# A change to a kernel

A Trainium2 kernel in raw Bass. Each change is traced through the code before it is run; then its result is given, and at the end why.

## The inputs

From the reference program:

~~~python
kernel_name = 'mk_macaron_d1_jaxref_r8_813a41'
~~~

The reference program's inputs, by name, type and shape:

~~~text
L0_attn_x: float32 [16, 512, 128]
L0_attn_Wq: float32 [128, 128]
L0_attn_bq: float32 [128]
L0_attn_Wk: float32 [128, 128]
L0_attn_bk: float32 [128]
L0_attn_Wv: float32 [128, 128]
L0_attn_bv: float32 [128]
L0_attn_Wo: float32 [128, 128]
L0_attn_bo: float32 [128]
L0_attn_head_mask: float32 [16]
L0_ffn_gate_w: float32 [8, 128]
L0_ffn_w_gate: float32 [8, 128, 176]
L0_ffn_w_up: float32 [8, 128, 176]
L0_ffn_w_down: float32 [8, 176, 128]
L0_ffn_sw_gate: float32 [128, 352]
L0_ffn_sw_up: float32 [128, 352]
L0_ffn_sw_down: float32 [352, 128]
~~~

## The kernel

This version passes the check below. Parts that the changes do not touch are left out, as marked.

~~~python
import concourse.bass as bass
from concourse import mybir
from contextlib import ExitStack
F32 = mybir.dt.float32
F32R = mybir.dt.float32r
BF16 = mybir.dt.bfloat16
ALU = mybir.AluOpType
ACT = mybir.ActivationFunctionType
AX = mybir.AxisListType
P = 128
D = 128
E, F, FS = 8, 176, 352
ROUTED, HID = E * F, E * F + FS
TILES = -(-HID // P)
RTILES = ROUTED // P
S = 512
NT = S // P
NB = 16
HEAD = 4
PARTS = 3
# ... lines 21 to 24 left out
PRODUCTS = ((0, 0), (0, 1), (1, 0))
# ... lines 26 to 30 left out
X_USES = ("m1", "o3", "norm", "out", "m2", "o0", "v", "x", "m3", "o1", "q", "k", "m0", "o2")
EPS = 1e-5
# ... lines 33 to 37 left out
class Turn:
    def __init__(self, j, k):
        self.j, self.k, self.par = j, k, k % 2
    def count(self, per, more=0):
        const = self.k * per + more
        return const if isinstance(self.j, int) else self.j * (2 * per) + const
    def half(self, per, more=0):
        const = (self.k // 2) * per + more
        return const if isinstance(self.j, int) else self.j * per + const
    def step(self, n):
        return Turn(self.j, self.k + n)
    def of(self, dram):
        return dram[self.k] if isinstance(self.j, int) else dram[self.j * 2 + self.k]
def need(eng, sem, value):
    if isinstance(value, int) and value <= 0:
        return
    eng.wait_ge(sem, value)
# ... lines 55 to 62 left out
def setup(nc, dram, w):
    with ExitStack() as ctx:
        sb = lambda name, shape: ctx.enter_context(nc.sbuf_tensor(name, shape, F32))
        sem = lambda name: ctx.enter_context(nc.semaphore(name))
        gate, up = sb("gate_full", [P, HID]), sb("up_full", [P, HID])
# ... lines 68 to 74 stand in the diff
        pool_filled = sem("pool_filled")
        block = ctx.enter_context(nc.Block())
        full_rows = HID // P * P
        last = width(TILES - 1)
        splits = [(gate_loaded, 32, gate[:], w.gate[0][:], w.gate[1][:]),
                  (up_loaded, 32, up[:], w.up[0][:], w.up[1][:]),
                  (down_loaded, 48, down[:, 0:TILES - 1, :], w.down[0][:, 0:TILES - 1, :], w.down[1][:, 0:TILES - 1, :]),
                  (down_loaded, 48, down[0:last, TILES - 1, :], w.down[0][0:last, TILES - 1, :],
                   w.down[1][0:last, TILES - 1, :]),
                  (qk_loaded, 32, wq[:], w.wq[0][:], w.wq[1][:]),
                  (qk_loaded, 32, wk[:], w.wk[0][:], w.wk[1][:])]
        @block.sync
# ... lines 87 to 94 stand in the diff
            sp.dma_start(w.gate_w[:], dram["gate_w_t"]).then_inc(attn_loaded, 16)
            sp.dma_start(w.rank[:], dram["rank"]).then_inc(attn_loaded, 16)
            sp.dma_start(w.wv[:], dram["wv_t"]).then_inc(attn_loaded, 16)
            sp.dma_start(wo[:], dram["wo_t"]).then_inc(attn_loaded, 16)
            sp.dma_start(mask_rows[:], dram["head_mask"].rearrange("(p a) -> p a", a=1)).then_inc(attn_loaded, 16)
            sp.dma_start(w.bq[:], dram["bq"].rearrange("(p a) -> p a", a=1)).then_inc(attn_loaded, 16)
            sp.dma_start(w.bk[:], dram["bk"].rearrange("(p a) -> p a", a=1)).then_inc(attn_loaded, 16)
            for dst, name in ((w.bv, "bv"), (w.bo, "bo")):
                sp.dma_start(dst[:], dram[name].rearrange("(a n) -> a n", a=1)
                             .to_broadcast([P, dram[name].shape[0]])).then_inc(attn_loaded, 16)
            sp.wait_ge(attn_loaded, 16 * 9)
# ... lines 106 to 112 stand in the diff
                          ).then_inc(down_loaded, 16)
            act.dma_start(down[0:last, TILES - 1, :], dram["sw_down"][full_rows - ROUTED:FS, :]
                          ).then_inc(down_loaded, 16)
            act.dma_start(w.ident[:], dram["identity"]).then_inc(consts_loaded, 16)
            act.dma_start(selector[:], dram["selector"]).then_inc(consts_loaded, 16)
            for loaded, value, full, high, _ in splits:
                act.wait_ge(loaded, value)
                nc.scalar.activation(high, full, ACT.Copy).then_inc(high_done, 1)
# ... lines 121 to 128 left out
        def _(dve):
            nc.vector.memset(w.minus_half[:], -0.5)
            nc.vector.memset(w.selector[:], 0.0).then_inc(selector_cleared, 1)
            for n, (_, _, full, high, low) in enumerate(splits):
                dve.wait_ge(high_done, n + 1)
                nc.vector.tensor_tensor(low, full, high.bitcast(F32), ALU.subtract).then_inc(low_done, 1)
# ... lines 135 to 142 left out
class NormBuffers:
    def __init__(self, sb):
        self.stats = sb("stats", [P, NT, 6])
        self.mean_sum, self.mean_diff, self.m2 = sb("mean_sum", [P, NT]), sb("mean_diff", [P, NT]), sb("m2", [P, NT])
        self.mean, self.diff2, self.var_within = sb("mean", [P, NT]), sb("diff2", [P, NT]), sb("var_within", [P, NT])
        self.var_eps, self.rstd = sb("var_eps", [P, NT]), sb("rstd", [P, NT])
def normalisation(nc, dve, x_in, xn, n, x_in_loaded, stats_done, var_ready, rstd_ready, normed, xn_turned):
    V = nc.vector
    STEPS = 3
    def norm_stats(b):
        dve.wait_ge(x_in_loaded[b.par], b.half(16, 16))
        for t in range(NT):
            last = V.bn_stats(n.stats[:, t, :], x_in[b.par][:, t, :])
        last.then_inc(stats_done, 1)
    def norm_var(b):
        even_mean, even_m2, odd_mean, odd_m2 = (n.stats[:, :, i] for i in (1, 2, 4, 5))
        dve.wait_ge(stats_done, b.count(STEPS, 1))
        V.tensor_tensor(n.mean_sum[:], even_mean, odd_mean, ALU.add)
        V.tensor_tensor(n.mean_diff[:], even_mean, odd_mean, ALU.subtract)
        V.tensor_tensor(n.m2[:], even_m2, odd_m2, ALU.add).then_inc(stats_done, 1)
        dve.wait_ge(stats_done, b.count(STEPS, 2))
        V.tensor_scalar(n.mean[:], n.mean_sum[:], 0.5, None, ALU.mult)
        V.scalar_tensor_tensor(n.diff2[:], n.mean_diff[:], 0.25, n.mean_diff[:], ALU.mult, ALU.mult)
        V.tensor_scalar(n.var_within[:], n.m2[:], 1.0 / D, EPS, ALU.mult, ALU.add).then_inc(stats_done, 1)
        dve.wait_ge(stats_done, b.count(STEPS, 3))
        need(dve, rstd_ready, b.count(1))
        V.tensor_tensor(n.var_eps[:], n.diff2[:], n.var_within[:], ALU.add).then_inc(var_ready, 1)
    def norm_apply(b):
        dve.wait_ge(rstd_ready, b.count(1, 1))
        need(dve, xn_turned, b.count(1))
        for t in range(NT):
            last = V.tensor_scalar(xn[:, t, :], x_in[b.par][:, t, :], n.mean[:, t:t + 1],
                                   n.rstd[:, t:t + 1], ALU.subtract, ALU.mult)
        last.then_inc(normed, 1)
    return norm_stats, norm_var, norm_apply
def statistics(nc, dve, x_in, n, x_in_loaded, stats_done, var_ready, applied, steps_applied):
    V = nc.vector
    STEPS = 3
    def norm_stats(b):
        dve.wait_ge(x_in_loaded[b.par], b.half(16, 16))
        for t in range(NT):
            last = V.bn_stats(n.stats[:, t, :], x_in[b.par][:, t, :])
        last.then_inc(stats_done, 1)
    def norm_var(b):
        even_mean, even_m2, odd_mean, odd_m2 = (n.stats[:, :, i] for i in (1, 2, 4, 5))
        dve.wait_ge(stats_done, b.count(STEPS, 1))
        V.tensor_tensor(n.mean_sum[:], even_mean, odd_mean, ALU.add)
        V.tensor_tensor(n.mean_diff[:], even_mean, odd_mean, ALU.subtract)
        V.tensor_tensor(n.m2[:], even_m2, odd_m2, ALU.add).then_inc(stats_done, 1)
        dve.wait_ge(stats_done, b.count(STEPS, 2))
        need(dve, applied, b.count(steps_applied))
        V.tensor_scalar(n.mean[:], n.mean_sum[:], 0.5, None, ALU.mult)
        V.scalar_tensor_tensor(n.diff2[:], n.mean_diff[:], 0.25, n.mean_diff[:], ALU.mult, ALU.mult)
        V.tensor_scalar(n.var_within[:], n.m2[:], 1.0 / D, EPS, ALU.mult, ALU.add).then_inc(stats_done, 1)
        dve.wait_ge(stats_done, b.count(STEPS, 3))
        V.tensor_tensor(n.var_eps[:], n.diff2[:], n.var_within[:], ALU.add).then_inc(var_ready, 1)
    return norm_stats, norm_var
# ... lines 200 to 205 stand in the diff
        sem = lambda n: ctx.enter_context(nc.semaphore(f"{name}_{n}"))
        pair = lambda make, n, *a: [make(f"{n}{i}", *a) for i in range(2)]
# ... lines 208 to 224 stand in the diff
        hid_high = [sb(f"hid_high{i}", [P, S], F32R) for i in range(RING)]
        hid_low = [sb(f"hid_low{i}", [P, S], F32R) for i in range(RING)]
        yt = sb("yt", [P, S])
        p_gate, p_up = pair(pb, "p_gate"), pair(pb, "p_up")
        p_spread = pb("p_spread")
        p_y = pair(pb, "p_y")
        p_prep = pb("p_prep")
# ... lines 232 to 237 stand in the diff
        route_step = sem("route_step")
        combine_turned, combine_copied = sem("combine_turned"), sem("combine_copied")
        gate_ready, up_ready, spread_ready = sem("gate_ready"), sem("up_ready"), sem("spread_ready")
        silu_ready, gated_ready, weighted_ready = sem("silu_ready"), sem("gated_ready"), sem("weighted_ready")
        high_ready, low_ready, down_done = sem("high_ready"), sem("low_ready"), sem("down_done")
        y_copied, y_turned, out_ready = sem("y_copied"), sem("y_turned"), sem("out_ready")
        ROUTE_PARTS = (2, 3, 3, 3, 4, 3, 4, 4)
# ... lines 245 to 250 stand in the diff
        @block.sync
        def _(sp):
            def load_in(b):
# ... lines 254 to 261 stand in the diff
                    store(b.step(-1))
            def store(b):
# ... lines 264 to 269 stand in the diff
                sp.wait_ge(stored[par], 16 * NB // 2)
        @block.tensor
        def _(pe):
            def three(out, weights, high, low, start, stop):
                nc.tensor.matmul(out, weights[0], high, start=start, stop=False)
                nc.tensor.matmul(out, weights[1], high, start=False, stop=False)
# ... lines 276 to 295 stand in the diff
            def gate_up(b, f):
                n, cols = width(f), slice(f * P, f * P + width(f))
                need(pe, silu_ready, b.count(TILES, f - 1))
                three(p_gate[f % 2][0:n, :], [g[:, cols] for g in w.gate], xt_high[b.par][:], xt_low[b.par][:],
                      True, True).then_inc(gate_ready, 1)
# ... lines 301 to 311 stand in the diff
                pe.wait_ge(low_ready, b.count(TILES, f + 1))
                if f == 0:
                    need(pe, out_ready, b.count(1, -1))
                three(p_y[b.par][:], [d[0:n, f, :] for d in w.down], hid_high[s][0:n, :], hid_low[s][0:n, :],
                      f == 0, f == TILES - 1).then_inc(down_done, 1)
            def final_transpose(b):
                pe.wait_ge(y_copied, b.count(1, 1))
                for t in range(NT):
                    last = nc.tensor.transpose(p_y[b.par][:, t * P:(t + 1) * P], yt[:, t * P:(t + 1) * P], w.ident[:])
                last.then_inc(y_turned, 1)
            def batch(b, first, last):
# ... lines 323 to 348 stand in the diff
                down(end, f)
# ... lines 350 to 372 stand in the diff
                need(act, gated_ready, b.count(TILES, f - 1))
                nc.scalar.activation(silu[f % 2][0:n, :], p_gate[f % 2][0:n, :], ACT.Silu).then_inc(silu_ready, 1)
            def high_tile(b, f):
                n, s = width(f), slot(b, f)
                if f < RTILES:
                    act.wait_ge(weighted_ready, b.count(RTILES, f + 1))
                else:
                    act.wait_ge(gated_ready, b.count(TILES, f + 1))
                need(act, down_done, b.count(TILES, f + 1 - RING))
                nc.scalar.activation(hid_high[s][0:n, :], hidden[s][0:n, :], ACT.Copy).then_inc(high_ready, 1)
            def y_copy(b):
                act.wait_ge(down_done, b.count(TILES, TILES))
                need(act, y_turned, b.count(1))
                nc.scalar.activation(yt[:], p_y[b.par][:], ACT.Copy).then_inc(y_copied, 1)
# ... lines 387 to 422 stand in the diff
                pool.wait_ge(high_ready, b.count(TILES, f + 1))
                nc.gpsimd.tensor_tensor(hid_low[s][0:n, :], hidden[s][0:n, :],
                                        hid_high[s][0:n, :].bitcast(F32), ALU.subtract).then_inc(low_ready, 1)
            def batch(b, first, last):
                for f in range(TILES):
                    if f > 0:
# ... lines 429 to 480 stand in the diff
                                                ALU.add, ALU.mult))
                    step(V.tensor_reduce(one["total"][:], small["exps"][:], AX.X, ALU.add))
                if part == 5:
                    step(V.reciprocal(one["total_inv"][:], one["total"][:]))
# ... lines 485 to 488 left out
                if part == 6:
                    step(V.tensor_reduce(one["sum2"][:], small["picked"][:], AX.X, ALU.add))
                    step(V.tensor_scalar(one["sum2_eps"][:], one["sum2"][:], TOPK_EPS, None, ALU.add))
                    step(V.reciprocal(one["sum2_inv"][:], one["sum2_eps"][:]))
# ... lines 493 to 499 stand in the diff
                    step(V.tensor_tensor(parts[2], rest[:], parts[1], ALU.subtract))
            def gated_tile(b, f):
                n, s = width(f), slot(b, f)
                dve.wait_ge(silu_ready, b.count(TILES, f + 1))
                dve.wait_ge(up_ready, b.count(TILES, f + 1))
                if f < RTILES:
                    out = gated[f % 2]
                else:
                    need(dve, low_ready, b.count(TILES, f + 1 - RING))
                    out = hidden[s]
# ... lines 510 to 516 stand in the diff
                dve.wait_ge(y_turned, b.count(1, 1))
                dve.wait_ge(x_res_loaded[b.par], b.half(16, 16))
                need(dve, stored[b.par], b.half(16))
                V.scalar_tensor_tensor(x_out[b.par][:], p_y[b.par][:].rearrange("p (t d) -> p t d", d=D), 0.5,
                                       x_res[b.par][:], ALU.mult, ALU.add).then_inc(out_ready, 1)
            def batch(b, first, last):
                for f in range(TILES):
                    if 0 < f <= RTILES:
                        weighted_tile(b, f - 1)
# ... lines 526 to 544 stand in the diff
            residual(Turn(0, NB - 1))
def attention(nc, w, src, dst):
    UNITS = NQ * NT
    AHEAD = 8
# ... lines 549 to 553 left out
    with ExitStack() as ctx:
        sb = lambda n, shape, dt=F32: ctx.enter_context(nc.sbuf_tensor(f"attn_{n}", shape, dt))
        pb = lambda n, shape=(P, S): ctx.enter_context(nc.psum_tensor(f"attn_{n}", list(shape), F32))
        sem = lambda n: ctx.enter_context(nc.semaphore(f"attn_{n}"))
        pair = lambda make, n, *a: [make(f"{n}{i}", *a) for i in range(2)]
        x_in = pair(sb, "x_in", [P, NT, D])
# ... lines 560 to 562 left out
        centred, xn = sb("centred", [P, NT, D]), sb("xn", [P, NT, D])
        xt, xt_high, xt_low = sb("xt", [P, S]), sb("xt_high", [P, S], F32R), sb("xt_low", [P, S], F32R)
        norm = NormBuffers(sb)
# ... lines 566 to 581 left out
        x_in_loaded, x_res_loaded, stored = pair(sem, "x_in_loaded"), pair(sem, "x_res_loaded"), pair(sem, "stored")
        stats_done, var_ready, norm_step = sem("stats_done"), sem("var_ready"), sem("norm_step")
        xt_high_ready, xt_low_ready = sem("xt_high_ready"), sem("xt_low_ready")
        high_ready, low_ready = ({o: sem(f"{o}_{n}_ready") for o in "qk"} for n in ("high", "low"))
        packed = pair(sem, "packed")
        max_tile, max_read, max_split = sem("max_tile"), sem("max_read"), sem("max_split")
        max_packed = pair(sem, "max_packed")
        exp_tile, exp_ready, pv_done = sem("exp_tile"), sem("exp_ready"), sem("pv_done")
        o_copied, sums_inverted = sem("o_copied"), sem("sums_inverted")
        x_bank_filled, x_bank_drained = sem("x_bank_filled"), sem("x_bank_drained")
        bias_ready = sem("bias_ready")
# ... lines 593 to 599 left out
        def uses(b, name):
            at = X_USES.index(name)
# ... lines 602 to 605 left out
        def _(sp):
            def load_in(b):
                need(sp, norm_step, b.count(NORM_STEPS, -NORM_STEPS))
                sp.dma_start(x_in[b.par][:], b.of(src_b)).then_inc(x_in_loaded[b.par], 16)
# ... lines 610 to 615 left out
            def pack_block(b, o, c):
                part = PRODUCTS[c][o == "k"]
# ... lines 618 to 649 left out
            begin, end = Turn(0, 0), Turn(0, NB - 1)
# ... lines 651 to 661 left out
        def _(pe):
# ... lines 663 to 790 left out
            begin, end = Turn(0, 0), Turn(0, NB - 1)
# ... lines 792 to 810 left out
        def _(act):
# ... lines 812 to 837 left out
            def copy_o(b, g, turned):
                act.wait_ge(pv_done, b.count(UNITS, (g + 1) * NT))
                need(act, x_bank_filled, turned)
                nc.scalar.activation(o_raw[g % 2][:], p_o[:], ACT.Copy).then_inc(o_copied, 1)
            def copy_ot(n):
                act.wait_ge(x_bank_filled, n + 1)
                nc.scalar.activation(ot[:], p_x[:], ACT.Copy).then_inc(x_bank_drained, 1)
# ... lines 845 to 883 left out
            begin, end = Turn(0, 0), Turn(0, NB - 1)
            for n in range(2):
                b, at = begin.step(n), (0, 4)[n]
# ... lines 887 to 897 left out
        def _(pool):
            G = nc.gpsimd
            def normalise_x(b, turned):
                per_row = lambda a: a[:].unsqueeze(2).to_broadcast([P, NT, D])
# ... lines 902 to 908 stand in the diff
            def x_rest(b):
                pool.wait_ge(xt_high_ready, b.count(1, 1))
                G.tensor_tensor(xt_low[:], xt[:], xt_high[:].bitcast(F32), ALU.subtract).then_inc(xt_low_ready, 1)
            def operand_low(b, o):
# ... lines 913 to 915 left out
            def split_max(b, g, turned):
# ... lines 917 to 919 left out
                G.tensor_tensor(out[:, :, 0, :], neg_max[g % 2][:], w.zeros[:], ALU.add).then_inc(max_split, 1)
# ... lines 921 to 923 left out
            def add_bias(b, drained):
                pool.wait_ge(x_res_loaded[b.par], b.half(16, 16))
                need(pool, x_bank_drained, drained)
                G.tensor_tensor(x_bias[:], x_res[b.par][:], w.bo[:].unsqueeze(1).to_broadcast([P, NT, D]),
                                ALU.add).then_inc(bias_ready, 1)
# ... lines 929 to 943 left out
            begin = Turn(0, 0)
# ... lines 945 to 953 left out
        def _(dve):
            V = nc.vector
            norm_stats, norm_var = statistics(nc, dve, x_in, norm, x_in_loaded, stats_done, var_ready,
# ... lines 957 to 966 left out
            def copy_values(b, n):
                dve.wait_ge(x_bank_filled, n + 1)
                need(dve, pv_done, b.count(UNITS, -UNITS))
                V.tensor_tensor(values[b.par][:, :, :, 0:HD],
                                p_x[:].rearrange("p (t h d) -> p t h d", t=NT, d=HD),
                                w.bv[:].rearrange("p (h d) -> p h d", d=HD).unsqueeze(1)
                                .to_broadcast([P, NT, HEADS, HD]), ALU.add).then_inc(x_bank_drained, 1)
            def normalise(b, g, n):
# ... lines 975 to 979 left out
                V.tensor_tensor(out, quads[:, :, :, 0:HD], sums_inv[:].unsqueeze(3)
                                .to_broadcast([P, NT, QUAD, HD]), ALU.mult).then_inc(x_bank_drained, 1)
            def residual(b, n):
# ... lines 983 to 985 left out
                V.tensor_tensor(x_out[b.par][:], p_x[:].rearrange("p (t d) -> p t d", d=D), x_bias[:],
                                ALU.add).then_inc(x_bank_drained, 1)
# ... lines 988 to 1015 left out
            begin, end = Turn(0, 0), Turn(0, NB - 1)
# ... lines 1017 to 1026 left out
class Weights:
    def __init__(self, nc, ctx):
        sb = lambda name, shape, dt=F32: ctx.enter_context(nc.sbuf_tensor(name, shape, dt))
        both = lambda name, shape: [sb(f"{name}_high", shape, F32R), sb(f"{name}_low", shape, F32R)]
        self.gate, self.up = both("gate", [P, HID]), both("up", [P, HID])
        self.down = both("down", [P, TILES, D])
        self.wq, self.wk = both("wq", [P, D]), both("wk", [P, D])
        self.wv, self.wo = sb("wv", [P, D]), sb("wo", [P, D])
        self.bq, self.bk, self.bv, self.bo = sb("bq", [P, 1]), sb("bk", [P, 1]), sb("bv", [P, D]), sb("bo", [P, D])
# ... lines 1036 to 1043 stand in the diff
def program(nc, dram, out):
    after_ffn = nc.dram_tensor("after_ffn", [NB * S, D], F32, kind="Internal").ap()
    after_attn = nc.dram_tensor("after_attn", [NB * S, D], F32, kind="Internal").ap()
    with ExitStack() as ctx:
        w = Weights(nc, ctx)
# ... lines 1049 to 1054 left out
def kernel(**inputs):
# ... lines 1056 to 1058 left out
    data = {k.replace("L0_attn_", "").replace("L0_ffn_", ""): np.asarray(v) for k, v in inputs.items()}
    arrays = {k: data[k] for k in ("x", "bq", "bk", "bv", "bo", "head_mask", "w_gate", "w_up", "w_down",
                                   "sw_gate", "sw_up", "sw_down")}
    by_d = lambda a: a.reshape(-1, NQ, QUAD, HD).transpose(0, 2, 3, 1).reshape(a.shape)
    arrays |= {"bq": by_d(data["bq"]), "bk": by_d(data["bk"])}
    arrays |= {"wq_t": by_d(data["Wq"].T), "wk_t": by_d(data["Wk"].T), "wv_t": data["Wv"].T, "wo_t": data["Wo"].T,
               "gate_w_t": data["gate_w"].T}
# ... lines 1066 to 1072 stand in the diff
    dram = {k[3:]: nc.dram_tensor(k, a.shape, mybir.dt.from_np(a.dtype), kind="ExternalInput").ap()
            for k, a in arrays.items()}
    out = nc.dram_tensor("out", (NB, S, D), F32, kind="ExternalOutput").ap()
    program(nc, dram, out)
    result = run_bass_kernel_spmd(nc, [arrays], core_ids=[0])
    return result.results[0]["out"]
~~~

## The check

Each version is built for the chip and then run in the instruction-level simulator with its race detector on. The run must end, and the outputs must be finite and agree with the reference within bounds. A version can fail by a data race, a semaphore race, a deadlock, NaN or inf, wrong values, a read of memory that it has not written, or a refusal by the build. The simulator fills memory that was never written with NaN and refuses most reads of bytes that still belong to an earlier tile.

## Change 1, to the kernel above

~~~diff
--- before.py
+++ after.py
@@ -68,7 +68,7 @@
         down = sb("down_full", [P, TILES, D])
         wq, wk = sb("wq_full", [P, D]), sb("wk_full", [P, D])
         wo, mask_rows = sb("wo_full", [P, D]), sb("mask_rows", [P, 1])
-        selector = sb("selector_full", [PARTS * E, ROUTED])
+        selector = sb("selector_full", [PARTS * E, P])
         gate_loaded, up_loaded, down_loaded = sem("gate_loaded"), sem("up_loaded"), sem("down_loaded")
         qk_loaded, attn_loaded, consts_loaded = sem("qk_loaded"), sem("attn_loaded"), sem("consts_loaded")
         selector_cleared, high_done, low_done = sem("selector_cleared"), sem("high_done"), sem("low_done")
@@ -87,8 +87,7 @@
         def _(sp):
             for dst, routed, shared, loaded in ((gate, dram["w_gate"], dram["sw_gate"], gate_loaded),
                                                 (up, dram["w_up"], dram["sw_up"], up_loaded)):
-                sp.dma_start(dst[:, 0:ROUTED].rearrange("d (e f) -> d e f", e=E),
-                             routed.rearrange("e d f -> d e f")).then_inc(loaded, 16)
+                sp.dma_start(dst[:, 0:ROUTED], routed).then_inc(loaded, 16)
                 sp.dma_start(dst[:, ROUTED:HID], shared).then_inc(loaded, 16)
             sp.dma_start(wq[:], dram["wq_t"]).then_inc(qk_loaded, 16)
             sp.dma_start(wk[:], dram["wk_t"]).then_inc(qk_loaded, 16)
@@ -106,7 +105,7 @@
         @block.scalar
         def _(act):
             act.dma_start(down[:, 0:RTILES, :],
-                          dram["w_down"].rearrange("e f d -> (e f) d").rearrange("(t p) d -> p t d", p=P)
+                          dram["w_down"]
                           ).then_inc(down_loaded, 16)
             act.dma_start(down[:, RTILES:TILES - 1, :],
                           dram["sw_down"][0:full_rows - ROUTED, :].rearrange("(t p) d -> p t d", p=P)
@@ -200,6 +199,7 @@
 def ffn(nc, name, w, src, dst):
     LAG = 3
     RING = 4
+    NT2 = 2 * NT
     with ExitStack() as ctx:
         sb = lambda n, shape, dt=F32: ctx.enter_context(nc.sbuf_tensor(f"{name}_{n}", shape, dt))
         pb = lambda n, shape=(P, S): ctx.enter_context(nc.psum_tensor(f"{name}_{n}", list(shape), F32))
@@ -208,17 +208,19 @@
         x_in = pair(sb, "x_in", [P, NT, D])
         x_res = pair(sb, "x_res", [P, NT, D])
         x_out = pair(sb, "x_out", [P, NT, D])
-        xn = sb("xn", [P, NT, D])
-        xt = sb("xt", [P, S])
+        xn = pair(sb, "xn", [P, NT, D])
+        xt = pair(sb, "xt", [P, S])
         xt_high, xt_low = pair(sb, "xt_high", [P, S], F32R), pair(sb, "xt_low", [P, S], F32R)
-        norm = NormBuffers(sb)
-        small = {n: sb(n, [P, NT, E]) for n in
+        stats = sb("stats", [P, NT2, 6])
+        moment = {n: sb(n, [P, NT2]) for n in
+                  ("mean_sum", "mean_diff", "m2", "mean", "diff2", "var_within", "var_eps", "rstd", "shift")}
+        small = {n: sb(n, [P, NT2, E]) for n in
                  ("z", "tanh", "first_ranks", "first", "z2", "is_second", "second_ranks", "second",
                   "chosen", "denominator", "exps", "inverse", "scores", "picked", "combine", "rest")}
-        one = {n: sb(n, [P, NT]) for n in
+        one = {n: sb(n, [P, NT2]) for n in
                ("top", "first_rank", "top2", "second_rank", "total", "total_inv", "sum2", "sum2_eps", "sum2_inv")}
-        combine_parts = sb("combine_parts", [P, NT, PARTS * E], BF16)
-        combine_t = pair(sb, "combine_t", [P, S], BF16)
+        combine_parts = sb("combine_parts", [P, NT2, PARTS * E], BF16)
+        combine_t = sb("combine_t", [P, 2, S], BF16)
         silu = pair(sb, "silu", [P, S])
         gated = pair(sb, "gated", [P, S])
         hidden = [sb(f"hidden{i}", [P, S]) for i in range(RING)]
@@ -232,6 +234,7 @@
         x_in_loaded, x_res_loaded, stored = pair(sem, "x_in_loaded"), pair(sem, "x_res_loaded"), pair(sem, "stored")
         zeroed = sem("zeroed")
         stats_done, var_ready, rstd_ready = sem("stats_done"), sem("var_ready"), sem("rstd_ready")
+        shift_ready = sem("shift_ready")
         normed, xn_turned, xt_copied = sem("normed"), sem("xn_turned"), sem("xt_copied")
         xt_high_ready, xt_low_ready = sem("xt_high_ready"), sem("xt_low_ready")
         logits_ready, z_ready, tanh_ready = sem("logits_ready"), sem("z_ready"), sem("tanh_ready")
@@ -245,6 +248,7 @@
         ROUTE_STEPS = sum(ROUTE_PARTS)
         src_b = src.rearrange("(b p t) d -> b p t d", p=P, t=NT)
         dst_b = dst.rearrange("(b p t) d -> b p t d", p=P, t=NT)
+        followed = lambda b: not (isinstance(b.j, int) and b.k >= NB - 2)
         slot = lambda turn, f: (turn.par * TILES + f) % RING
         assert 2 * TILES % RING == 0
         block = ctx.enter_context(nc.Block())
@@ -254,8 +258,8 @@
                 need(sp, normed, b.count(1, -1))
                 sp.dma_start(x_in[b.par][:], b.of(src_b)).then_inc(x_in_loaded[b.par], 16)
             def batch(b, first, last):
-                if not last:
-                    load_in(b.step(1))
+                if followed(b):
+                    load_in(b.step(2))
                 need(sp, out_ready, b.count(1, -1))
                 sp.dma_start(x_res[b.par][:], b.of(src_b)).then_inc(x_res_loaded[b.par], 16)
                 if not first:
@@ -264,6 +268,7 @@
                 sp.wait_ge(out_ready, b.count(1, 1))
                 sp.dma_start(b.of(dst_b), x_out[b.par][:]).then_inc(stored[b.par], 16)
             load_in(Turn(0, 0))
+            load_in(Turn(0, 1))
             all_batches(sp, batch)
             store(Turn(0, NB - 1))
             for par in range(2):
@@ -276,20 +281,24 @@
                 return nc.tensor.matmul(out, weights[0], low, start=False, stop=stop)
             def prep_transpose(b):
                 pe.wait_ge(normed, b.count(1, 1))
-                need(pe, combine_copied, b.count(1))
+                if b.par == 0:
+                    need(pe, combine_copied, b.half(1))
+                else:
+                    pe.wait_ge(xt_copied, b.count(1))
                 for t in range(NT):
-                    last = nc.tensor.transpose(p_prep[:, t * P:(t + 1) * P], xn[:, t, :], w.ident[:])
+                    last = nc.tensor.transpose(p_prep[:, t * P:(t + 1) * P], xn[b.par][:, t, :], w.ident[:])
                 last.then_inc(xn_turned, 1)
             def prep_logits(b):
-                pe.wait_ge(xt_copied, b.count(1, 1))
-                for t in range(NT):
-                    last = nc.tensor.matmul(p_prep[:, t * E:(t + 1) * E], xt[:, t * P:(t + 1) * P],
+                pe.wait_ge(xt_copied, b.count(1, 2))
+                for t in range(NT2):
+                    half, cols = t // NT, slice(t % NT * P, (t % NT + 1) * P)
+                    last = nc.tensor.matmul(p_prep[:, t * E:(t + 1) * E], xt[half][:, cols],
                                             w.gate_w[:], start=True, stop=True)
                 last.then_inc(logits_ready, 1)
             def prep_combine(b):
-                pe.wait_ge(route_step, b.count(ROUTE_STEPS, ROUTE_STEPS))
+                pe.wait_ge(route_step, b.half(ROUTE_STEPS, ROUTE_STEPS))
                 out = p_prep[:].bitcast(BF16)
-                for t in range(NT):
+                for t in range(NT2):
                     last = nc.tensor.transpose(out[0:PARTS * E, t * P:(t + 1) * P],
                                                combine_parts[:, t, :], w.ident16[:])
                 last.then_inc(combine_turned, 1)
@@ -301,11 +310,10 @@
                 need(pe, gated_ready, b.count(TILES, f - 1))
                 three(p_up[f % 2][0:n, :], [u[:, cols] for u in w.up], xt_high[b.par][:], xt_low[b.par][:],
                       True, True).then_inc(up_ready, 1)
-            def spread(b, f):
-                need(pe, weighted_ready, b.count(RTILES, f))
-                if f == 0:
-                    pe.wait_ge(combine_copied, b.count(1, 1))
-                nc.tensor.matmul(p_spread[:], w.selector[:, f * P:(f + 1) * P], combine_t[b.par][:],
+            def spread(b):
+                need(pe, weighted_ready, b.count(RTILES))
+                pe.wait_ge(combine_copied, b.half(1, 1))
+                nc.tensor.matmul(p_spread[:], w.selector[:], combine_t[:, b.par, :],
                                  start=True, stop=True).then_inc(spread_ready, 1)
             def down(b, f):
                 n, s = width(f), slot(b, f)
@@ -323,26 +331,29 @@
                 pe.wait_ge(xt_low_ready, b.count(1, 1))
                 for f in range(TILES):
                     gate_up(b, f)
-                    if f == 0 and first:
-                        prep_combine(b)
                     if f >= LAG:
                         down(b, f - LAG)
                     elif not first:
                         down(b.step(-1), TILES + f - LAG)
-                    if f < RTILES:
-                        spread(b, f)
+                    if f == 0:
+                        spread(b)
                     if f == 4 and not first:
                         final_transpose(b.step(-1))
-                    if not last:
-                        if f == 3:
-                            prep_transpose(b.step(1))
-                        if f == 4:
+                    if followed(b) and b.par == 0:
+                        if f == 8:
+                            prep_transpose(b.step(2))
+                        if f == 11:
+                            prep_transpose(b.step(3))
+                    if followed(b) and b.par == 1:
+                        if f == 0:
                             prep_logits(b.step(1))
-                        if f == TILES - 1:
+                        if f == 11:
                             prep_combine(b.step(1))
-            pe.wait_ge(zeroed, 2)
+            pe.wait_ge(zeroed, 1)
             prep_transpose(Turn(0, 0))
+            prep_transpose(Turn(0, 1))
             prep_logits(Turn(0, 0))
+            prep_combine(Turn(0, 0))
             all_batches(pe, batch)
             end = Turn(0, NB - 1)
             for f in range(TILES - LAG, TILES):
@@ -350,23 +361,31 @@
             final_transpose(end)
         @block.scalar
         def _(act):
+            def norm_apply(b):
+                act.wait_ge(shift_ready, b.half(1, 1))
+                need(act, xn_turned, b.count(1, -1))
+                for t in range(NT):
+                    at = b.par * NT + t
+                    last = nc.scalar.activation(xn[b.par][:, t, :], x_in[b.par][:, t, :], ACT.Identity,
+                                                bias=moment["shift"][:, at:at + 1], scale=moment["rstd"][:, at:at + 1])
+                last.then_inc(normed, 1)
             def xt_copy(b):
                 act.wait_ge(xn_turned, b.count(1, 1))
-                need(act, logits_ready, b.count(1))
-                need(act, xt_low_ready, b.count(1))
-                nc.scalar.activation(xt[:], p_prep[:], ACT.Copy).then_inc(xt_copied, 1)
+                need(act, logits_ready, b.half(1))
+                need(act, xt_low_ready, b.count(1, -1))
+                nc.scalar.activation(xt[b.par][:], p_prep[:], ACT.Copy).then_inc(xt_copied, 1)
             def xt_split(b):
                 act.wait_ge(xt_copied, b.count(1, 1))
                 need(act, up_ready, b.count(TILES, -TILES))
-                nc.scalar.activation(xt_high[b.par][:], xt[:], ACT.Copy).then_inc(xt_high_ready, 1)
+                nc.scalar.activation(xt_high[b.par][:], xt[b.par][:], ACT.Copy).then_inc(xt_high_ready, 1)
             def tanh(b):
-                act.wait_ge(z_ready, b.count(1, 1))
+                act.wait_ge(z_ready, b.half(1, 1))
                 nc.scalar.activation(small["tanh"][:], small["z"][:], ACT.Tanh, scale=0.5).then_inc(tanh_ready, 1)
             def combine_copy(b):
-                act.wait_ge(combine_turned, b.count(1, 1))
-                need(act, spread_ready, b.count(RTILES, -RTILES))
-                nc.scalar.activation(combine_t[b.par][0:PARTS * E, :], p_prep[:].bitcast(BF16)[0:PARTS * E, 0:S],
-                                     ACT.Copy).then_inc(combine_copied, 1)
+                act.wait_ge(combine_turned, b.half(1, 1))
+                need(act, spread_ready, b.count(1))
+                nc.scalar.activation(combine_t[0:PARTS * E, :, :].rearrange("p b s -> p (b s)"),
+                                     p_prep[:].bitcast(BF16)[0:PARTS * E, :], ACT.Copy).then_inc(combine_copied, 1)
             def silu_tile(b, f):
                 n = width(f)
                 act.wait_ge(gate_ready, b.count(TILES, f + 1))
@@ -387,36 +406,48 @@
             def batch(b, first, last):
                 for f in range(TILES):
                     silu_tile(b, f)
-                    if f == 0:
-                        combine_copy(b)
                     if f > 0:
                         high_tile(b, f - 1)
                     elif not first:
                         high_tile(b.step(-1), TILES - 1)
                     if f == 3 and not first:
                         y_copy(b.step(-1))
-                    if not last:
+                    if f == 5 and not last:
+                        xt_split(b.step(1))
+                    if followed(b) and b.par == 0:
+                        if f == 6:
+                            norm_apply(b.step(2))
+                        if f == 8:
+                            norm_apply(b.step(3))
+                        if f == 9:
+                            xt_copy(b.step(2))
+                        if f == 12:
+                            xt_copy(b.step(3))
+                    if followed(b) and b.par == 1:
                         if f == 3:
-                            xt_copy(b.step(1))
-                        if f == 4:
-                            xt_split(b.step(1))
-                        if f == 6:
                             tanh(b.step(1))
+                        if f == 12:
+                            combine_copy(b.step(1))
+            norm_apply(Turn(0, 0))
+            norm_apply(Turn(0, 1))
             xt_copy(Turn(0, 0))
+            xt_copy(Turn(0, 1))
             xt_split(Turn(0, 0))
             tanh(Turn(0, 0))
+            combine_copy(Turn(0, 0))
             all_batches(act, batch)
             high_tile(Turn(0, NB - 1), TILES - 1)
             y_copy(Turn(0, NB - 1))
         @block.gpsimd
         def _(pool):
-            def rstd_batch(b):
-                pool.wait_ge(var_ready, b.count(1, 1))
+            def rstd_duo(b):
+                pool.wait_ge(var_ready, b.half(1, 1))
                 need(pool, normed, b.count(1))
-                nc.gpsimd.tensor_tensor(norm.rstd[:], norm.var_eps[:], w.minus_half[:], ALU.pow).then_inc(rstd_ready, 1)
+                nc.gpsimd.tensor_tensor(moment["rstd"][:], moment["var_eps"][:], w.minus_half[:],
+                                        ALU.pow).then_inc(rstd_ready, 1)
             def xt_rest(b):
                 pool.wait_ge(xt_high_ready, b.count(1, 1))
-                nc.gpsimd.tensor_tensor(xt_low[b.par][:], xt[:], xt_high[b.par][:].bitcast(F32),
+                nc.gpsimd.tensor_tensor(xt_low[b.par][:], xt[b.par][:], xt_high[b.par][:].bitcast(F32),
                                         ALU.subtract).then_inc(xt_low_ready, 1)
             def low_tile(b, f):
                 n, s = width(f), slot(b, f)
@@ -429,52 +460,77 @@
                         low_tile(b, f - 1)
                     elif not first:
                         low_tile(b.step(-1), TILES - 1)
-                    if not last:
-                        if f == 1:
-                            rstd_batch(b.step(1))
-                        if f == 5:
-                            xt_rest(b.step(1))
-            for par in range(2):
-                nc.gpsimd.memset(combine_t[par][:], 0.0).then_inc(zeroed, 1)
-            rstd_batch(Turn(0, 0))
+                    if f == 4 and followed(b) and b.par == 0:
+                        rstd_duo(b.step(2))
+                    if f == 6 and not last:
+                        xt_rest(b.step(1))
+            nc.gpsimd.memset(combine_t[:], 0.0).then_inc(zeroed, 1)
+            rstd_duo(Turn(0, 0))
             xt_rest(Turn(0, 0))
             all_batches(pool, batch)
             low_tile(Turn(0, NB - 1), TILES - 1)
         @block.vector
         def _(dve):
             V = nc.vector
-            per_token = lambda a: a[:].unsqueeze(2).to_broadcast([P, NT, E])
-            logits = p_prep[:, 0:NT * E].rearrange("p (t e) -> p t e", e=E)
-            norm_stats, norm_var, norm_apply = normalisation(
-                nc, dve, x_in, xn, norm, x_in_loaded, stats_done, var_ready, rstd_ready, normed, xn_turned)
+            per_token = lambda a: a[:].unsqueeze(2).to_broadcast([P, NT2, E])
+            logits = p_prep[:, 0:NT2 * E].rearrange("p (t e) -> p t e", e=E)
+            m = moment
+            STATS_STEPS = 4
+            def norm_stats(b):
+                dve.wait_ge(x_in_loaded[b.par], b.half(16, 16))
+                for t in range(NT):
+                    last = V.bn_stats(stats[:, b.par * NT + t, :], x_in[b.par][:, t, :])
+                last.then_inc(stats_done, 1)
+            def norm_var(b, part):
+                even_mean, even_m2, odd_mean, odd_m2 = (stats[:, :, i] for i in (1, 2, 4, 5))
+                if part == 0:
+                    dve.wait_ge(stats_done, b.half(STATS_STEPS, 2))
+                    V.tensor_tensor(m["mean_sum"][:], even_mean, odd_mean, ALU.add)
+                    V.tensor_tensor(m["mean_diff"][:], even_mean, odd_mean, ALU.subtract)
+                    V.tensor_tensor(m["m2"][:], even_m2, odd_m2, ALU.add).then_inc(stats_done, 1)
+                if part == 1:
+                    dve.wait_ge(stats_done, b.half(STATS_STEPS, 3))
+                    need(dve, shift_ready, b.half(1))
+                    V.tensor_scalar(m["mean"][:], m["mean_sum"][:], 0.5, None, ALU.mult)
+                    V.scalar_tensor_tensor(m["diff2"][:], m["mean_diff"][:], 0.25, m["mean_diff"][:], ALU.mult, ALU.mult)
+                    V.tensor_scalar(m["var_within"][:], m["m2"][:], 1.0 / D, EPS, ALU.mult, ALU.add
+                                    ).then_inc(stats_done, 1)
+                    dve.wait_ge(stats_done, b.half(STATS_STEPS, 4))
+                    need(dve, rstd_ready, b.half(1))
+                    V.tensor_tensor(m["var_eps"][:], m["diff2"][:], m["var_within"][:], ALU.add).then_inc(var_ready, 1)
+                if part == 2:
+                    dve.wait_ge(rstd_ready, b.half(1, 1))
+                    need(dve, normed, b.count(1))
+                    V.scalar_tensor_tensor(m["shift"][:], m["mean"][:], -1.0, m["rstd"][:], ALU.mult, ALU.mult
+                                           ).then_inc(shift_ready, 1)
             def route(b, part):
-                z, rank = small["z"], w.rank
+                z, rank = small["z"], w.rank[:, 0:1, :].to_broadcast([P, NT2, E])
                 done = [sum(ROUTE_PARTS[:part])]
                 def step(instruction):
                     instruction.then_inc(route_step, 1)
                     done[0] += 1
-                    dve.wait_ge(route_step, b.count(ROUTE_STEPS, done[0]))
+                    dve.wait_ge(route_step, b.half(ROUTE_STEPS, done[0]))
                 if part == 0:
-                    dve.wait_ge(logits_ready, b.count(1, 1))
-                    need(dve, tanh_ready, b.count(1))
+                    dve.wait_ge(logits_ready, b.half(1, 1))
+                    need(dve, tanh_ready, b.half(1))
                     step(V.tensor_reduce(one["top"][:], logits, AX.X, ALU.max))
                     V.tensor_tensor(z[:], logits, per_token(one["top"]), ALU.subtract).then_inc(z_ready, 1)
-                    dve.wait_ge(z_ready, b.count(1, 1))
-                    step(V.scalar_tensor_tensor(small["first_ranks"][:], z[:], 0.0, rank[:], ALU.is_equal, ALU.mult))
+                    dve.wait_ge(z_ready, b.half(1, 1))
+                    step(V.scalar_tensor_tensor(small["first_ranks"][:], z[:], 0.0, rank, ALU.is_equal, ALU.mult))
                 if part == 1:
                     step(V.tensor_reduce(one["first_rank"][:], small["first_ranks"][:], AX.X, ALU.max))
-                    step(V.tensor_tensor(small["first"][:], rank[:], per_token(one["first_rank"]), ALU.is_equal))
+                    step(V.tensor_tensor(small["first"][:], rank, per_token(one["first_rank"]), ALU.is_equal))
                     step(V.scalar_tensor_tensor(small["z2"][:], small["first"][:], -3e38, z[:], ALU.mult, ALU.add))
                 if part == 2:
                     step(V.tensor_reduce(one["top2"][:], small["z2"][:], AX.X, ALU.max))
                     step(V.tensor_tensor(small["is_second"][:], small["z2"][:], per_token(one["top2"]), ALU.is_equal))
-                    step(V.tensor_tensor(small["second_ranks"][:], small["is_second"][:], rank[:], ALU.mult))
+                    step(V.tensor_tensor(small["second_ranks"][:], small["is_second"][:], rank, ALU.mult))
                 if part == 3:
                     step(V.tensor_reduce(one["second_rank"][:], small["second_ranks"][:], AX.X, ALU.max))
-                    step(V.tensor_tensor(small["second"][:], rank[:], per_token(one["second_rank"]), ALU.is_equal))
+                    step(V.tensor_tensor(small["second"][:], rank, per_token(one["second_rank"]), ALU.is_equal))
                     step(V.tensor_tensor(small["chosen"][:], small["first"][:], small["second"][:], ALU.add))
                 if part == 4:
-                    dve.wait_ge(tanh_ready, b.count(1, 1))
+                    dve.wait_ge(tanh_ready, b.half(1, 1))
                     step(V.tensor_scalar(small["denominator"][:], small["tanh"][:], -1.0, 1.0, ALU.mult, ALU.add))
                     step(V.reciprocal(small["inverse"][:], small["denominator"][:]))
                     step(V.scalar_tensor_tensor(small["exps"][:], small["tanh"][:], 1.0, small["inverse"][:],
@@ -493,7 +549,7 @@
                     step(V.scalar_tensor_tensor(cw[:], small["picked"][:], SCALE, per_token(one["sum2_inv"]),
                                                 ALU.mult, ALU.mult))
                 if part == 7:
-                    need(dve, combine_turned, b.count(1))
+                    need(dve, combine_turned, b.half(1))
                     step(V.tensor_copy(parts[0], cw[:]))
                     step(V.tensor_tensor(rest[:], cw[:], parts[0], ALU.subtract))
                     step(V.tensor_copy(parts[1], rest[:]))
@@ -510,7 +566,7 @@
                 V.tensor_tensor(out[0:n, :], silu[f % 2][0:n, :], p_up[f % 2][0:n, :], ALU.mult).then_inc(gated_ready, 1)
             def weighted_tile(b, f):
                 dve.wait_ge(gated_ready, b.count(TILES, f + 1))
-                dve.wait_ge(spread_ready, b.count(RTILES, f + 1))
+                dve.wait_ge(spread_ready, b.count(1, 1))
                 need(dve, low_ready, b.count(TILES, f + 1 - RING))
                 V.tensor_tensor(hidden[slot(b, f)][:], gated[f % 2][:], p_spread[:], ALU.mult).then_inc(weighted_ready, 1)
             def residual(b):
@@ -526,19 +582,21 @@
                     gated_tile(b, f)
                     if f == 5 and not first:
                         residual(b.step(-1))
-                    if not last:
-                        if f == 0:
-                            norm_stats(b.step(1))
-                        if f == 1:
-                            norm_var(b.step(1))
-                        if f == 2:
-                            norm_apply(b.step(1))
-                        if 5 <= f < 5 + len(ROUTE_PARTS):
-                            route(b.step(1), f - 5)
+                    if followed(b) and b.par == 0:
+                        if f < 2:
+                            norm_stats(b.step(2 + f))
+                        if f in (2, 3):
+                            norm_var(b.step(2), f - 2)
+                        if f == 5:
+                            norm_var(b.step(2), 2)
+                    if followed(b) and b.par == 1:
+                        if 2 <= f < 2 + len(ROUTE_PARTS):
+                            route(b.step(1), f - 2)
             begin = Turn(0, 0)
             norm_stats(begin)
-            norm_var(begin)
-            norm_apply(begin)
+            norm_stats(Turn(0, 1))
+            for part in range(3):
+                norm_var(begin, part)
             for part in range(len(ROUTE_PARTS)):
                 route(begin, part)
             all_batches(dve, batch)
@@ -902,7 +960,7 @@
                 at = lambda n: b.count(NORM_STEPS, n)
                 pool.wait_ge(var_ready, b.count(1, 1))
                 G.tensor_tensor(centred[:], x_in[b.par][:], per_row(norm.mean), ALU.subtract).then_inc(norm_step, 1)
-                G.tensor_tensor(norm.rstd[:], norm.var_eps[:], w.minus_half[:], ALU.pow).then_inc(norm_step, 1)
+                G.tensor_tensor(norm.rstd[:], norm.var_eps[:], w.minus_half[:, 0:NT], ALU.pow).then_inc(norm_step, 1)
                 pool.wait_ge(norm_step, at(2))
                 need(pool, x_bank_filled, turned)
                 G.tensor_tensor(xn[:], centred[:], per_row(norm.rstd), ALU.mult).then_inc(norm_step, 1)
@@ -1036,8 +1094,8 @@
         self.gate_w = sb("gate_w", [P, E])
         self.rank = sb("rank", [P, NT, E])
         self.ident, self.ident16 = sb("ident", [P, P]), sb("ident16", [P, P], BF16)
-        self.selector = sb("selector", [P, ROUTED], BF16)
-        self.minus_half = sb("minus_half", [P, NT])
+        self.selector = sb("selector", [P, P], BF16)
+        self.minus_half = sb("minus_half", [P, 2 * NT])
         self.pack = {o: [sb(f"{o}_pack{i}", [P, NQ, S], F32R) for i in range(2)] for o in "qk"}
         self.values = [sb(f"values{i}", [P, NT, HEADS, COLS]) for i in range(2)]
         self.zeros = sb("zeros", [P, QUAD, NT])
@@ -1066,7 +1124,12 @@
     arrays["head_mask"] = np.repeat(data["head_mask"], HD)
     arrays["identity"] = np.eye(P, dtype=np.float32)
     arrays["rank"] = np.ascontiguousarray(np.broadcast_to(np.arange(E, 0, -1, dtype=np.float32), (P, NT, E)))
-    expert = np.arange(ROUTED) // F
+    tile_units = P // E
+    units = lambda a: a.reshape(E, -1, RTILES, tile_units, a.shape[-1])
+    by_tile = lambda a: units(a.transpose(0, 2, 1)[:, None]).transpose(4, 2, 0, 3, 1).reshape(D, ROUTED)
+    arrays |= {"w_gate": by_tile(data["w_gate"]), "w_up": by_tile(data["w_up"]),
+               "w_down": data["w_down"].reshape(E, RTILES, tile_units, D).transpose(0, 2, 1, 3).reshape(P, RTILES, D)}
+    expert = np.arange(P) // tile_units
     arrays["selector"] = (np.arange(PARTS * E)[:, None] % E == expert[None, :]).astype(np.float32)
     arrays = {f"in_{k}": np.ascontiguousarray(a) for k, a in arrays.items()}
     nc = bacc.Bacc("TRN2", target_bir_lowering=False, num_devices=1)
~~~

### Trace

1. Hunks in order.
   - Setup: `selector_full` becomes [24, 128]; gate, up and down arrive already permuted by the host.
   - `ffn`: adds `NT2` = 8; pairs `xn` and `xt`; adds `stats`, the `moment` tiles and `shift_ready`; widens `small`, `one` and `combine_parts`; merges `combine_t` into [P, 2, S].
   - SP: `load_in` now runs two batches ahead, with two loads in the prologue.
   - PE: transposes, logits and combine run per pair of batches in `p_prep`; `spread` runs once per batch into `p_spread`.
   - ACT: gains `norm_apply`; `xt_copy`, `xt_split`, `tanh` and `combine_copy` are rescheduled.
   - Pool: `rstd_duo`, one memset, `xt_rest` at f = 6.
   - DVE: local `norm_stats`, `norm_var` in three parts, `route` over 8 token groups.
   - Attention slices `minus_half`; `Weights` resizes `selector` and `minus_half`; the host permutes the weights.

2. Host layout. F = 176 = 11·16, so `tile_units` = 16. `by_tile` turns (E, F, D) into (E, 1, 11, 16, D), and its transpose gives D, tile, expert, unit: 1408 columns. `w_down` becomes (E, 16, 11, D), reshaped to [128, 11, 128]. Column p of every tile and partition p of every down tile are both expert p // 16, unit p % 16. `expert = np.arange(P) // tile_units` says the same, so one spread product serves all eleven tiles. This closes.

3. PSUM. Do eight transposes fit `p_prep`? 8·128 bf16 elements are 2048 bytes, exactly one bank. Logits use 64 fp32 columns. Banks: `p_gate` 2, `p_up` 2, `p_spread` 1, `p_y` 2, `p_prep` 1, in all 8, unchanged. Each logits matmul is its own start-and-stop group, and clearing bits leaves its neighbours' data, as the Trainium skill's PSUM page states. Closed.

4. `p_prep` reuse. Batch 3's transpose waits `xt_copied` ≥ 3, so batch 2's copy is finished. Logits for pair 1 wait `xt_copied` ≥ 4. The combine transpose waits for every `route_step` of the pair, hence for the DVE reads of the logits. The next even transpose waits `combine_copied` ≥ pair index. Each overwrite follows its reader.

5. New operands. ACT's `Identity` takes `shift` and `rstd` as [P, 1] pointers, which the ScalarE page allows. `shift` is written after `rstd_ready`, and ACT waits `shift_ready`, so both are written before the read. `x·rstd − mean·rstd` is the same normalisation. Pool's pow has [P, 8] operands throughout, matching the wider `minus_half`; attention slices it back to 4. `rank[:, 0:1, :]` broadcasts a row equal for all t. `combine_t` partitions 24 and up are zeroed: PE waits `zeroed` ≥ 1, and ACT's copy follows PE through `combine_turned`. All closed.

6. WAR on the new buffers. `xn[par]` for batch i waits `xn_turned` ≥ i−1, covering batch i−2. `xt[par]` waits `xt_low_ready` ≥ i−1 and the prior pair's logits. `x_in[par]` waits `normed` ≥ i−1. `combine_t` for pair d waits `spread_ready` ≥ 2d. `p_spread` waits `weighted_ready` ≥ 11·b. Closed.

7. Prologue order. SP loads 0 and 1 with no waits (counts −1 and 0). DVE does stats 0, 1 and var 0; `rstd_duo` fires; part 2 gives `shift`; ACT applies 0 and 1. PE transposes 0, waits `xt_copied` ≥ 1, transposes 1, then logits. ACT runs `xt_copy` 0 and 1, `xt_split` 0, then `tanh`. DVE route 0 meets `tanh` at part 4. No cycle.

8. Batch 0 in DVE: f = 0 `norm_stats(2)`, f = 1 `norm_stats(3)`. SP's batch 0 issues load 2 (`normed` ≥ 1), then `x_res` 0, and makes no store because it is first. SP's batch 1 begins with load 3 (`normed` ≥ 2). Both are met by the prologue, so stats 2 and 3 proceed. Var parts run at f = 2, 3 and 5, Pool's at 4, applies at ACT f = 6 and 8, transposes at PE f = 8 and 11. This trip closes.

9. Batch 1. SP: load 3, `x_res` 1 (count 0), `store(0)` waiting `out_ready` ≥ 1. That increment is `residual(0)`, at DVE batch 1 f = 5. In this odd batch DVE calls `route` from f = 2, whose logits need `xt_copied` ≥ 4, done at ACT batch 0 f = 12. Part 4 at f = 6 meets `tanh` from ACT f = 3; the combine at PE f = 11 follows part 7 at f = 9. The batch completes.

10. Batch 2: is load 5 issued before DVE waits for it? In DVE, `if f < 2: norm_stats(b.step(2 + f))` gives `norm_stats(Turn(0, 5))` at f = 1. Its wait is `x_in_loaded[1]` ≥ `half(16, 16)` = 2·16 + 16 = 48. Odd loads are 1, 3 and 5, so 48 needs load 5.
    SP issues load 5 from `load_in(b.step(2))` in its batch 3. Before that, its batch 2 runs load 4 (`normed` ≥ 3, met), `x_res` 2 (`out_ready` ≥ 1, met), then `store(b.step(-1))`, which is `store(1)`. That executes `sp.wait_ge(out_ready, b.count(1, 1))`, value 2.

11. Who raises `out_ready` to 2? Only `residual(1)`, which DVE calls at `if f == 5 and not first: residual(b.step(-1))` in batch 2. DVE stands at f = 1 of that batch, four tiles earlier.
    So DVE waits on load 5, load 5 sits behind SP's wait in `store(1)`, and that wait needs DVE's f = 5. Could load 3 or anything else supply the missing 16? Semaphore `x_in_loaded[1]` is raised only by odd `load_in` calls, and two of them give 32. The cycle stands.

12. Does the omitted body of `all_batches` matter? It hides how batches are unrolled, but SP's and DVE's queues take their batches in sequence. The same cycle would arise in any even batch b ≥ 2 with `followed(b)`: stats b+3 at f = 1 against `store(b−1)`, which needs f = 5. The old code waited at f = 0 for a load that SP issued at the start of the same batch, ahead of the store.

13. Space: `xn` and `xt` add 4 KiB and `small` 2 KiB, while the resident selector gives back 2.25 KiB; the total cannot be formed from the printed lines. Every race suspicion in steps 4 to 6 closed. The certain fault is the SP/DVE cycle in the third batch of the first FFN, independent of timing. The forecast is a hang there.

Verdict before the run: it deadlocks (chance of passing: 4 in 100).

### Result

The version deadlocked.

~~~text
DeadlockException: Deadlock detected!
simulate(): machine quiescent with 47 timeline(s) still parked — deadlock:
  core 0 I-155: parked on SemWait { wait: SyncWait { sync_type: semaphore, id: 143, ant_name: Some("ffn1_out_ready"), wait_mode: sem_ge_imm, wait_value: Some(2), wait_reg: None }, receive_overhead_ns: 0 }
  core 0 I-2086: parked on SemWait { wait: SyncWait { sync_type: semaphore, id: 137, ant_name: Some("ffn1_weighted_ready"), wait_mode: sem_ge_imm, wait_value: Some(24), wait_reg: None }, receive_overhead_ns: 4 }
  core 0 I-2875: parked on SemWait { wait: SyncWait { sync_type: semaphore, id: 138, ant_name: Some("ffn1_high_ready"), wait_mode: sem_ge_imm, wait_value: Some(30), wait_reg: None }, receive_overhead_ns: 35 }
  core 0 I-3485: parked on SemWait { wait: SyncWait { sync_type: semaphore, id: 111, ant_name: Some("ffn1_x_in_loaded1"), wait_mode: sem_ge_imm, wait_value: Some(48), wait_reg: None }, receive_overhead_ns: 7 }
[cut]
~~~

## Trying a fix

Steps 10 and 11 found this: I-155's `ffn1_out_ready` at 2 is SP's `store(1)`, and I-3485's `ffn1_x_in_loaded1` at 48 is DVE's wait for load 5. The repair must put both loads of a pair ahead of the even batch's store.

~~~diff
--- before.py
+++ after.py
@@ -259,6 +259,7 @@
                 sp.dma_start(x_in[b.par][:], b.of(src_b)).then_inc(x_in_loaded[b.par], 16)
             def batch(b, first, last):
-                if followed(b):
+                if followed(b) and b.par == 0:
                     load_in(b.step(2))
+                    load_in(b.step(3))
                 need(sp, out_ready, b.count(1, -1))
                 sp.dma_start(x_res[b.par][:], b.of(src_b)).then_inc(x_res_loaded[b.par], 16)
~~~

Load 5 now precedes `store(1)`. Its own wait, `normed` at 4, is met by ACT in batch 0 at f = 8, after both readers of load 3. Batch 0 needs only the prologue's two increments, and batch 12 issues loads 14 and 15, so the count is unchanged. No space is added. The remaining risks are the left-out `all_batches` grouping, which likely keeps pairs whole, and a later race or numeric fault that the hang hid. Chance of passing: 86 in 100.

The patched version passed the check.

The run confirms that the loads of a pair, issued ahead of the even batch's store, end the hang; the patched version was not run on a chip. The patch cures the fault and keeps the pairing. "The repair must put both loads" is too strong: `norm_stats` for b + 3 could instead move behind `residual`, with the steps that depend on it. The forecast guessed at `all_batches`.

## Why change 1 failed

A queue's wait may not stand ahead of a load when the step that would satisfy it comes, in the consumer's queue, behind the wait for that load. The rule comes from the code and the message. The original kernel was protected because the load that DVE awaited came first in the same SP batch. A chip would hang too (not run): the Trainium skill's debugging page names unsatisfiable semaphore waits as a cause.

The trace in hindsight. Steps 10 and 11 decided it. Step 13 is false in "the resident selector gives back 2.25 KiB": 1408 columns shrink to 128 of bf16, so it is 1280·2 = 2560 bytes, 2.5 KiB. The finding does not rest on it. Step 12 leans on the left-out `all_batches`, for batch order only; the parked values agree. The patched version settles the open space total and, in the simulator, the race doubts of steps 4 to 6. No second fault showed.

To carry over. When a prefetch is moved further ahead, check for each consumer wait that the load stands in the issuing queue before any wait that the same consumer satisfies only behind its wait for that load, separately for even and odd batches.
